# A change to a kernel

A Trainium2 kernel in raw Bass. Each change is traced through the code before it is run; then its result is given, and at the end why.

## The inputs

From the reference program:

~~~python
kernel_name = 'mk_perceiver_d2_seqx_r4_2c8ace'
~~~

The reference program's inputs, by name, type and shape:

~~~text
x: float32 [1, 128, 256]
ctx_768: float32 [1, 12544, 192]
mask_1x1xSxS2_bk0: bool [1, 1, 128, 12544]
L0_xattn_Wq: float32 [256, 256]
L0_xattn_bq: float32 [256]
L0_xattn_Wk: float32 [192, 256]
L0_xattn_bk: float32 [256]
L0_xattn_Wv: float32 [192, 256]
L0_xattn_bv: float32 [256]
L0_xattn_Wo: float32 [256, 256]
L0_xattn_bo: float32 [256]
L0_attn_Wk: float32 [64, 256]
L0_attn_Wv: float32 [64, 256]
L0_attn_Wq: float32 [64, 256]
L0_attn_Wg: float32 [1, 256]
L0_attn_bg: float32 [1]
L0_attn_Wo: float32 [256, 64]
L0_ffn_W1: float32 [1024, 256]
L0_ffn_b1: float32 [1024]
L0_ffn_W2: float32 [256, 1024]
L0_ffn_b2: float32 [256]
L1_xattn_ln_gamma: float32 [256]
L1_xattn_ln_beta: float32 [256]
L1_xattn_Wq: float32 [256, 1024]
L1_xattn_Wkv: float32 [192, 2048]
L1_xattn_Wo: float32 [1024, 256]
L1_xattn_bo: float32 [256]
L1_attn_Wq: float32 [256, 256]
L1_attn_Wk: float32 [256, 256]
L1_attn_Wv: float32 [256, 256]
L1_attn_Wo: float32 [256, 256]
L1_attn_alibi_slopes: float32 [16]
L1_attn_power: float32 [1]
L1_ffn_packed_weight: int32 [16384]
L1_ffn_weight_scale: float32 [1]
L1_ffn_bias: float32 [256]
~~~

## The kernel

This version passes the check below. Parts that the changes do not touch are left out, as marked.

~~~python
from contextlib import ExitStack
import numpy as np
import concourse.bass as bass
from concourse import mybir
F32 = mybir.dt.float32
F32R = mybir.dt.float32r
BF16 = mybir.dt.bfloat16
I32 = mybir.dt.int32
U8 = mybir.dt.uint8
ALU = mybir.AluOpType
ACT = mybir.ActivationFunctionType
AX_X = mybir.AxisListType.X
AX_XY = mybir.AxisListType.XY
P = 128
T = 128
C = 256
CKV = 192
S2 = 12544
H = 16
HQ = H * T
D0 = C // H
D1 = 64
INNER = H * D1
M0 = 64
FF = 4 * C
CH = 896
NCH = S2 // CH
TPC = CH // P
NB = CH // 2
HALVES = 2 * TPC
GROUPS = H // 2
NSUP = NCH // 2
WARM_UP = 4
TURN_WARM = 12
UNIT = 2 * P
NUNIT = S2 // UNIT
OUTER = 7
INNER_UNITS = NUNIT // OUTER
GROUP = 4
GK = GROUP * UNIT
NGROUP = 14
QUARTERS = 4
CLAMP = 10000.0
EPS_LN = 1e-5
BIG = 1.0e30
K_ID, K_TRI, K_ONE, K_DIST, K_SEL, K_HEAD = 0, 128, 256, 384, 512, 640
K_PAR = 648
K_COUNT = 650
K_HOT = 714
K_END = 745
R_BV0, R_BO0, R_B2, R_BO1, R_FB = range(5)
W_AH, W_AL, W_BH, W_BL = range(4)
X_AH, X_AL, X_B = range(3)
PAIRS = [(W_AH, X_AH), (W_AL, X_AH), (W_AH, X_AL), (W_BH, X_B), (W_BL, X_B)]
LIST = [["K0", "F", "K1", "S", "K2", "K3", "W", "m", "m", "m", "V0", "V1", "m", "m", "V2", "V3", "m", "m"]]
LIST += [["S", "m", "m", "m", "W", "m", "m"]] * 5
LIST += [["W", "R0", "R1", "V4", "V5", "V6", "R2", "R3", "L", "", "", "S"]]
UNITS = 2 * H
def steps():
    out, n, m = [], 0, 0
    for items in LIST:
        row = []
        for item in items:
            if item in ("S", "W"):
                row.append((item, 0, None))
                continue
            kind, i = item[:1], int(item[1:] or 0)
            if kind == "m":
                i, m = m, m + 1
            if kind:
                row.append((kind, i, n))
            n += 1
        out.append(row)
    return out, n
STEPS, USES = steps()
BANKS = 3
USED_BY = {n: (kind, i) for row in STEPS for kind, i, n in row if n is not None}
assert USES % BANKS == 0
def use_bank(n):
    return 5 + n % BANKS
def bank_of(kind, i):
    return use_bank(next(n for n, use in USED_BY.items() if use == (kind, i)))
def user_before(n):
    at = n - BANKS
    while at % USES not in USED_BY:
        at -= BANKS
    kind, i = USED_BY[at % USES]
    return kind, i, at < 0
# ... lines 89 to 91 left out
TURNS = ["x0", "o0", "x1", "x2", "x3", "x4", "o4", "x5"]
def turn(tag):
    return TURNS.index(tag) + 1
class Signals(dict):
# ... lines 96 to 98 left out
    def __missing__(self, name):
        self[name] = self.ctx.enter_context(self.nc.semaphore(name))
        return self[name]
def perceiver(nc, a, out):
    with ExitStack() as ctx:
        S = Signals(nc, ctx)
        def sb(name, shape, dt=F32):
            return ctx.enter_context(nc.sbuf_tensor(name, shape, dt))
        ps = ctx.enter_context(nc.psum_tensor("ps", [P, 8, 512], F32))
        raw = sb("raw", [P, 2, CH])
        ct = sb("ct", [P, 2, 3, CH], F32R)
        khl = sb("khl", [P, 2, 2, CH], F32R)
        ks = sb("ks", [P, 2 * GROUPS * CH], F32R)
        qp = sb("qp", [P, 2, 2, T], F32R)
        dm = sb("dm", [P, 2, 4, T], F32R)
# ... lines 114 to 118 left out
        pr = sb("pr", [P, 4, 1024])
# ... lines 120 to 123 left out
        wv0 = sb("wv0", [P, 4, C], F32R)
# ... lines 125 to 148 left out
        nsel = sb("nsel", [P, P], F32R)
# ... lines 150 to 155 left out
        cu2 = sb("cu2", [P, H, 2])
# ... lines 157 to 162 left out
        large = sb("large", [P, 1])
        clipf = sb("clipf", [1, 1], I32)
        cnt = sb("cnt", [P, 64])
# ... lines 166 to 169 left out
        wsum = sb("wsum", [P, 2])
# ... lines 171 to 174 left out
        on = sb("on", [P, C])
# ... lines 176 to 197 left out
        fb = wraw_flat[:, 0:512].rearrange("p (h j) -> p h j", h=H)
# ... lines 199 to 208 left out
        ones = con[:, K_ONE:K_ONE + P]
        dist = con[:, K_DIST:K_DIST + P]
        headsel = con[:, K_HEAD:K_HEAD + 8]
        def bank(b, n=1):
            return ps[:, b:b + n, :].rearrange("p b n -> p (b n)")
        ctx_t = a["ctxT"]
        rows_d = nc.dram_tensor("maxima", (1, HQ), F32, kind="Internal").ap()
# ... lines 216 to 342 left out
        def _(pool):
            pool.sem_inc(S["e0_lo"], 1)
# ... lines 345 to 359 left out
            def split_lo0(c, b):
                pool.wait_ge(S["e0_hi"], c + 1)
                pool.wait_ge(S["e0_lo"], c + 1)
                nc.gpsimd.tensor_tensor(ct[:, b, X_AL, :], raw[:, 0, :], ct[:, b, X_AH, :].bitcast(F32),
                                        ALU.subtract).then_inc(S["e0_alo"], 1)
                pool.wait_ge(S["e0_alo"], c + 1)
                nc.gpsimd.tensor_tensor(ct[64:P, b, X_B, :], raw[64:P, 1, :],
                                        ct[64:P, b, X_B, :].bitcast(F32), ALU.subtract
                                        ).then_inc(S["e0_lo"], 1)
            def spread_half(c, b):
                pool.wait_ge(S["e0_chain"], 8 * c + 3)
                pool.wait_ge(S["e0_row"], 4 * c)
                carry_waits()
                nc.gpsimd.tensor_tensor(dm[:, :, :, :].rearrange("p k j q -> p (k j) q"),
                                        ident.unsqueeze(1).to_broadcast([P, 8, T]),
                                        mr[:, b, 0:8].bitcast(F32).unsqueeze(2).to_broadcast([P, 8, T]), ALU.mult
                                        ).then_inc(S["e0_dm_half"], 1)
            split_lo0(0, 0)
            pool.wait_ge(S["e0_lo"], 2)
            nc.gpsimd.memset(ks[96:P, 0:GROUPS * CH].bitcast(F32), 1.0).then_inc(S["ks_ones"], 1)
            pool.wait_ge(S["ks_ones"], 1)
            pool.wait_ge(S["qs_rows"], 192)
            spread_half(0, 0)
            pool.wait_ge(S["e0_dm_half"], 1)
            split_lo0(1, 1)
            pool.wait_ge(S["e0_lo"], 3)
# ... lines 386 to 388 left out
            while width > 1:
# ... lines 390 to 392 left out
                pool.wait_ge(S["mask_halved"], n)
            nc.gpsimd.memset(ks[96:P, GROUPS * CH:].bitcast(F32), 1.0).then_inc(S["ks_ones"], 1)
            pool.wait_ge(S["ks_ones"], 2)
            with pool.Fori(2, NCH, 2) as c:
                for b in range(2):
                    spread_half(c + b - 1, 1 - b)
                    split_lo0(c + b, b)
            spread_half(NCH - 1, 1)
            pool.wait_ge(S["e0_dm_half"], NCH)
            pool.wait_ge(S["thr"], 1)
            pool.wait_ge(S["ld_ffw"], 32)
            pool.wait_ge(S["e0_lo"], NCH + 1)
            for n in range(4):
                w, k = ffw[:, 1024 * n:1024 * n + 1024], n // 2
# ... lines 407 to 474 left out
        def _(act):
            act.sem_inc(S["e0_exp"], 2)
# ... lines 477 to 489 left out
            def split_hi0(c, b, half=None):
                if half != 1:
                    act.wait_ge(S["e0_raw"], 48 * (c + 1))
                    act.wait_ge(S["e0_vproj"], TPC * (c - 1))
                    nc.scalar.copy(ct[:, b, X_AH, :], raw[:, 0, :])
                if half != 0:
                    nc.scalar.copy(ct[:, b, X_B, :], raw[:, 1, :]).then_inc(S["e0_hi"], 1)
            def key_block_hi(c, i):
                t, n = i // 2, i % 2
                act.wait_ge(S["e0_kproj"], 4 * c + i + 1)
                nc.scalar.activation(khl[:, 0, t, n * NB:(n + 1) * NB], ps[:, bank_of("K", i), 0:NB], ACT.Identity,
                                     bias=bk0[:, t:t + 1]).then_inc(S["e0_khi"], 1)
            def value_tile(c, b, t):
                act.wait_ge(S["e0_vproj"], TPC * c + t + 1)
                nc.scalar.copy(v17_v[:, b, t, :, 0:D0],
                               ps[:, bank_of("V", t), 0:C].rearrange("p (h d) -> p h d", h=H)).then_inc(S["e0_v"], 1)
            def max_row(c, i):
                act.wait_ge(S["e0_row"], 4 * c + i + 1)
                nc.scalar.copy(qs[96:P, 512 * i:512 * i + 512], ps[96:P, bank_of("R", i), :]).then_inc(S["e0_top"], 1)
            def fall_spread(c):
                act.wait_ge(S["e0_fall"], c + 1)
                act.wait_ge(S["e0_factor"], c)
                nc.scalar.activation(fb, fall[:, :].unsqueeze(2).to_broadcast([P, H, 32]), ACT.Exp
                                     ).then_inc(S["e0_spread"], 1)
            def factor_copy(c):
                act.wait_ge(S["e0_factor"], c + 1)
                act.wait_ge(S["e0_scaled"], c)
                nc.scalar.copy(fs, ps[:, bank_of("F", 0), :]).then_inc(S["e0_factor_sb"], 1)
            act.wait_ge(S["e0_raw"], 48)
            nc.scalar.copy(ct[:, 0, X_AH, :], raw[:, 0, :])
            nc.scalar.copy(ct[:, 0, X_B, :], raw[:, 1, :]).then_inc(S["e0_hi"], 1)
            for i in range(4):
                key_block_hi(0, i)
            act.wait_ge(S["v_ones"], 2)
            for t in range(4):
                value_tile(0, 0, t)
            act.wait_ge(S["e0_raw"], 96)
            nc.scalar.copy(ct[:, 1, X_AH, :], raw[:, 0, :])
            nc.scalar.copy(ct[:, 1, X_B, :], raw[:, 1, :]).then_inc(S["e0_hi"], 1)
            for i in range(2):
                max_row(0, i)
            for t in range(4, TPC):
                value_tile(0, 0, t)
            for i in range(2, 4):
                max_row(0, i)
            fall_spread(0)
            def exponentials(c, b, t):
                for u in (2 * t, 2 * t + 1):
                    g = HALVES * c + u
                    act.wait_ge(S["e0_ok"], g + 1)
                    act.wait_ge(S["e0_score"], g + 29)
                    act.wait_ge(S["e0_pv"], g + 11)
                    nc.scalar.activation(pr[:, (HALVES * b + u) % 4, :], bank(2 * (u % 2), 2), ACT.Exp
                                         ).then_inc(S["e0_exp"], 1)
            exponentials(0, 0, 0)
            def chunk0(c, b, i2, nxt=True, split=True):
                for t in range(TPC):
                    for kind, i, n in STEPS[t]:
                        if kind == "S" and t < TPC - 1:
                            exponentials(c, b, t + 1)
                        elif kind == "F":
                            factor_copy(c)
                        elif not nxt:
                            continue
                        elif kind == "S":
                            fall_spread(c + 1)
                            exponentials(c + 1, 1 - b, 0)
                        elif kind == "K":
                            if i == 0:
                                act.wait_ge(S[f"e0_keys{b}"], 192 * (i2 + 1))
                                act.wait_ge(S["e0_head"], UNITS * (c + 1))
                            key_block_hi(c + 1, i)
                        elif kind == "V":
                            if i == 0:
                                act.wait_ge(S["e0_pv"], HALVES * (c + 1))
                            value_tile(c + 1, 1 - b, i)
                        elif kind == "R":
                            if i % 2 == 0:
                                act.wait_ge(S["e0_score"], HALVES * (c + 1) + 27 + i // 2)
                                act.wait_ge(S["e0_row_out"], 16 * (c + 1))
                            max_row(c + 1, i)
                    if split and t == 0:
                        split_hi0(c + 2, b)
# ... lines 573 to 575 left out
            chunk0(NCH - 2, 0, NSUP - 1, split=False)
            chunk0(NCH - 1, 1, NSUP - 1, nxt=False, split=False)
            act.wait_ge(S["e0_pv"], HALVES * NCH + 14)
            nc.scalar.copy(oacc[:, :, :].rearrange("p a q -> p (a q)"), ps[:, 4, :]).then_inc(S["o0_read"], 1)
            def onT_copy(tag):
                transposed(tag, ps[:, 0, 0:2 * T], onT[:, :, :].rearrange("p k t -> p (k t)"))
# ... lines 582 to 671 left out
        def _(dve):
            V = nc.vector
# ... lines 674 to 718 left out
            V.tensor_copy(nsel[:, :], con[:, K_SEL:K_SEL + P]).then_inc(S["nsel"], 1)
# ... lines 720 to 729 left out
            dve.sem_inc(S["qp"], 1)
# ... lines 731 to 734 left out
            def key_block_lo(c, i):
                t, n = i // 2, i % 2
                dve.wait_ge(S["e0_khi"], 4 * c + i + 1)
                V.scalar_tensor_tensor(khl[:, 1, t, n * NB:(n + 1) * NB], ps[:, bank_of("K", i), 0:NB],
                                       bk0[:, t:t + 1], khl[:, 0, t, n * NB:(n + 1) * NB].bitcast(F32),
                                       ALU.add, ALU.subtract).then_inc(S["e0_klo"], 1)
            def unit_max(c, m, n):
                h, half = unit_of(m)[4], unit_of(m)[3]
                if m % 16 == 0:
                    dve.wait_ge(S["e0_chain"], 8 * c)
                dve.wait_ge(S["e0_head"], UNITS * c + m + 1)
                V.tensor_reduce(cu2[:, h, half:half + 1], ps[:, use_bank(n), 0:NB], AX_X, ALU.max
                                ).then_inc(S["e0_red"], 1)
            def half_maxima(c, b, z):
                part = slice(8 * z, 8 * z + 8)
                done = 8 * c + 3 * z
                dve.wait_ge(S["e0_red"], UNITS * c + 16 * z + 16)
                V.tensor_tensor(cm[:, part], cu2[:, part, 0], cu2[:, part, 1], ALU.max).then_inc(S["e0_chain"], 1)
                dve.wait_ge(S["e0_chain"], done + 1)
                V.tensor_tensor(mx[:, part], mx[:, part], cm[:, part], ALU.max).then_inc(S["e0_chain"], 1)
                dve.wait_ge(S["e0_chain"], done + 2)
                V.tensor_scalar(mr[:, b, part], mx[:, part], CLAMP, -CLAMP, ALU.min, ALU.max
                                ).then_inc(S["e0_chain"], 1)
                if z == 0:
                    return
                dve.wait_ge(S["e0_chain"], done + 3)
                dve.wait_ge(S["e0_row"], 4 * c + 2 * z)
                V.tensor_tensor(dm[:, :, :, :].rearrange("p k j q -> p (k j) q"),
                                ident.unsqueeze(1).to_broadcast([P, 8, T]),
                                mr[:, b, part].bitcast(F32).unsqueeze(2).to_broadcast([P, 8, T]), ALU.mult
                                ).then_inc(S["e0_dm"], 1)
            def after_maxima(c, b):
                done = 8 * c + 6
                V.tensor_reduce(peak[:, :], mr[:, b, :].bitcast(F32), AX_X, ALU.max, apply_absolute_value=True
                                ).then_inc(S["e0_chain"], 1)
                dve.wait_ge(S["e0_spread"], c)
                V.tensor_tensor(fall[:, :], mr[:, 1 - b, :].bitcast(F32), mr[:, b, :].bitcast(F32), ALU.subtract
                                ).then_inc(S["e0_fall"], 1)
                dve.wait_ge(S["e0_chain"], done + 1)
                dve.wait_ge(S["e0_flag"], c)
                V.tensor_scalar(large[:, :], peak[:, :], 0.9 * CLAMP, None, ALU.is_ge).then_inc(S["e0_chain"], 1)
                dve.wait_ge(S["e0_chain"], done + 2)
                dve.sem_inc(S["e0_large"], 1)
            def clip_flag(c):
                dve.wait_ge(S["e0_flag"], c + 1)
                V.tensor_scalar(clipf[:, :], ps[0:1, bank_of("L", 0), 0:1], 0.5, None, ALU.is_gt
                                ).then_inc(S["e0_clipf"], 1)
                dve.wait_ge(S["e0_clipf"], c + 1)
                dve.sem_inc(S["carried_clip"], 1)
                return dve.value_load(clipf[0:1, 0:1], min_val=0, max_val=1)
            def prepare(c, b, t, flag):
                for kind, i, n in STEPS[t]:
                    if kind == "S" and (t < TPC - 1 or c < NCH):
                        clip(c - 1 + (t + 1) // TPC, (t + 1) % TPC, flag)
                    elif c == NCH:
                        if kind == "K" and i == 1:
                            rescale(c - 1)
                    elif kind == "K":
                        key_block_lo(c, i)
                        if i == 1 and c > 0:
                            rescale(c - 1)
                    elif kind == "m":
                        unit_max(c, i, n)
                        if i == 18:
                            half_maxima(c, b, 0)
                        if i == UNITS - 1:
                            half_maxima(c, b, 1)
                            after_maxima(c, b)
                    elif kind == "L":
                        flag = clip_flag(c)
                        with dve.If(flag < 1):
                            dve.sem_inc(S["e0_ok"], HALVES)
                            dve.sem_inc(S["clip_min"], HALVES)
                            dve.sem_inc(S["clip_max"], HALVES)
                return flag
            def rescale(c):
                dve.wait_ge(S["e0_factor_sb"], c + 1)
                dve.wait_ge(S["e0_pv"], HALVES * c + 14)
                V.tensor_tensor(ps[:, 4, :], ps[:, 4, :], fs, ALU.mult).then_inc(S["e0_scaled"], 1)
            def clip_half(c, u):
                k, z = HALVES * c + u, u % 2
                s = bank(2 * z, 2)
                if u == 0:
                    dve.wait_ge(S["e0_nm"], 16 * c + 16)
                dve.wait_ge(S["e0_score"], k + 29)
                V.scalar_tensor_tensor(s, nm[:, 1024 * z:1024 * z + 1024], CLAMP, s, ALU.add, ALU.min
                                       ).then_inc(S["clip_min"], 1)
                dve.wait_ge(S["clip_min"], k + 1)
                V.scalar_tensor_tensor(s, nm[:, 1024 * z:1024 * z + 1024], -CLAMP, s, ALU.add, ALU.max
                                       ).then_inc(S["clip_max"], 1)
                dve.wait_ge(S["clip_max"], k + 1)
                dve.sem_inc(S["e0_ok"], 1)
            def clip(c, t, flag):
                if flag is not None:
                    with dve.If(flag > 0):
                        clip_half(c, 2 * t)
                        clip_half(c, 2 * t + 1)
            flag = None
            for c in range(-1, NCH):
                for t in range(TPC):
                    flag = prepare(c + 1, (c + 1) % 2, t, flag)
                    if c == NCH - 1 and t == 0:
                        dve.wait_ge(S["ld_ffw"], 32)
                        for k in range(2):
                            V.tensor_reduce(wsum[:, k:k + 1], ffw[:, 2048 * k:2048 * k + 2048], AX_X, ALU.add,
                                            apply_absolute_value=True).then_inc(S["wsum"], 1)
                if c == 1:
                    dve.wait_ge(S["mask_halved"], 5)
                    words = mflat4[:, :].rearrange("p (u w) -> p u w", w=UNIT // 4)
                    V.tensor_reduce(cnt[:, 0:NUNIT], words[:, :, 0:2], AX_X, ALU.max).then_inc(S["mask_any"], 1)
# ... lines 845 to 1078 left out
        def _(pe):
            mm = nc.tensor.matmul
            pe.sem_inc(S["e0_score"], 28)
# ... lines 1082 to 1106 left out
            def bank_free(c, n):
                kind, i, earlier = user_before(n)
                x = c - 1 if earlier else c
                if kind == "K":
                    pe.wait_ge(S["e0_klo"], 4 * x + i + 1)
                elif kind == "F":
                    pe.wait_ge(S["e0_factor_sb"], c)
                elif kind == "m":
                    pe.wait_ge(S["e0_red"], UNITS * x + i + 1)
                elif kind == "V":
                    pe.wait_ge(S["e0_v"], TPC * x + i + 1)
                elif kind == "R":
                    pe.wait_ge(S["e0_top"], 4 * x + i + 1)
                elif kind == "L":
                    pe.wait_ge(S["e0_clipf"], x + 1)
            def project0(c, b, i, n):
                t, half = i // 2, i % 2
                if i == 0:
                    pe.wait_ge(S["e0_lo"], c + 2)
                dst = ps[:, use_bank(n), 0:NB]
                for j, (w, xx) in enumerate(PAIRS):
                    last = mm(dst, wk0[:, w, t * P:(t + 1) * P], ct[:, b, xx, half * NB:(half + 1) * NB],
                              start=(j == 0), stop=(j == 4))
                last.then_inc(S["e0_kproj"], 1)
            def values0(c, b, t, n):
                for j, (w, xx) in enumerate(PAIRS):
                    last = mm(ps[:, use_bank(n), 0:C], ct[:, b, xx, t * P:(t + 1) * P], wv0[:, w, :],
                              start=(j == 0), stop=(j == 4))
                last.then_inc(S["e0_vproj"], 1)
            def unit_scores(c, m, n):
                t, r, e, half, h = unit_of(m)
                if m % 16 == 0:
                    pe.wait_ge(S["e0_khi"], 4 * c + 2 * t + 2)
                part = slice(32 * r, 32 * r + 32)
                mm(ps[:, use_bank(n), 0:NB], qp[part, t, e, :], khl[part, 0, t, half * NB:(half + 1) * NB],
                   start=True, stop=True).then_inc(S["e0_head"], 1)
            def minus_max_row(c, i, n):
                if i // 2 == 0:
                    pe.wait_ge(S["e0_dm_half"], c + 1)
                else:
                    pe.wait_ge(S["e0_dm"], c + 1)
                mm(ps[:, use_bank(n), :], nsel[:, :], dm[:, i % 2, :, :].rearrange("p j q -> p (j q)"),
                   start=True, stop=True).then_inc(S["e0_row"], 1)
            def factors(c, n):
                pe.wait_ge(S["e0_spread"], c + 1)
                for k in range(4):
                    last = mm(ps[:, use_bank(n), k * T:(k + 1) * T], fb[:, 4 * k:4 * k + 4, :].rearrange("p h j -> p (h j)"),
                              ident, start=True, stop=True)
                last.then_inc(S["e0_factor"], 1)
            def large_sum(c, n):
                pe.wait_ge(S["e0_large"], c + 1)
                mm(ps[:, use_bank(n), 0:1], ones, large[:, :], start=True, stop=True).then_inc(S["e0_flag"], 1)
            def tile(c, b, count, t, ones=2):
                for z in range(2):
                    if t == 0:
                        pe.wait_ge(S["ks_ones"], ones)
                        pe.wait_ge(S[f"e0_keys{b}"], 192 * count)
                        pe.wait_ge(S["e0_top"], 4 * c + 2 * z + 2)
                    scores0(c, b, 2 * t + z)
            def weigh_tile(c, b, t):
                if t == 0:
                    pe.wait_ge(S["e0_scaled"], c + 1)
                for z in range(2):
                    weigh0(c, b, 2 * t + z)
            def step0(c, b, count, t, first=False, only=None):
                x, xb = c + 1, 1 - b
                for kind, i, n in STEPS[t]:
                    if kind == "S" and not first:
                        if t < TPC - 1:
                            tile(c, b, count, t + 1)
                        elif only is None:
                            tile(c + 1, 1 - b, count + b, 0)
                    elif kind == "W" and not first:
                        weigh_tile(c, b, t)
                    elif kind not in "SW":
                        prepare(x, xb, kind, i, n, first, only)
            def prepare(c, b, kind, i, n, first, only):
                if only and kind not in only or first and kind == "F":
                    return
                if not (first and n < BANKS):
                    if first and user_before(n)[0] == "F":
                        pass
                    else:
                        bank_free(c, n)
                if kind == "K":
                    project0(c, b, i, n)
                elif kind == "F":
                    factors(c - 1, n)
                elif kind == "m":
                    unit_scores(c, i, n)
                elif kind == "V":
                    values0(c, b, i, n)
                elif kind == "R":
                    minus_max_row(c, i, n)
                elif kind == "L":
                    large_sum(c, n)
            def scores0(c, b, u):
                z, t = u % 2, u // 2
                pe.wait_ge(S["e0_exp"], HALVES * c + u + 1)
                for k in range(4):
                    gg = 4 * z + k
                    last = mm(ps[:, 2 * z + k // 2, (k % 2) * 256:(k % 2) * 256 + 256],
                              ks_v[:, b, gg, t * P:(t + 1) * P], qs[:, gg * 256:gg * 256 + 256],
                              start=True, stop=True)
                last.then_inc(S["e0_score"], 1)
            def weigh0(c, b, u):
                z, t = u % 2, u // 2
                pe.wait_ge(S["e0_exp"], HALVES * c + u + 3)
                pe.wait_ge(S["e0_v"], TPC * c + t + 1)
                for k in range(8):
                    h = 8 * z + k
                    j = h % 4
                    last = mm(ps[32 * j:32 * j + 17, 4, (h // 4) * T:(h // 4 + 1) * T],
                              v17_v[:, b, t, h, :], pr[:, (HALVES * b + u) % 4, k * T:(k + 1) * T],
                              start=False, stop=True, skip_group_check=True)
                last.then_inc(S["e0_pv"], 1)
            pe.wait_ge(S["w0_lo"], 1)
            pe.wait_ge(S["qp"], 1)
            pe.wait_ge(S["zero"], 1)
            mm(ps[:, 4, :], zero[:, 0:P], zero[:, :], start=True, stop=True).then_inc(S["e0_pv"], 14)
            pe.wait_ge(S["nsel"], 1)
            for t in range(TPC):
                step0(-1, 1, None, t, first=True)
            pe.wait_ge(S["qs_rows"], 192)
            tile(0, 0, 1, 0, ones=1)
            with pe.Fori(0, (NCH - 2) // 2) as i2:
                for b in range(2):
                    for t in range(TPC):
                        step0(2 * i2 + b, b, i2 + 1, t)
            for t in range(TPC):
                step0(NCH - 2, 0, NSUP, t)
            for t in range(TPC):
                step0(NCH - 1, 1, NSUP, t, only="F")
                if t == 1:
                    pe.wait_ge(S["e0_red"], UNITS * NCH)
                    pe.wait_ge(S["e0_top"], 4 * NCH)
                    pe.wait_ge(S["e0_v"], TPC * NCH)
                    pe.wait_ge(S["e0_clipf"], NCH)
                    pe.wait_ge(S["mask_any"], 1)
                    mm(ps[0:NUNIT, 5, 4:5], cnt[:, 0:NUNIT], ones[:, 0:1], start=True, stop=True)
                    pe.wait_ge(S["wsum"], 2)
                    mm(ps[:, 5, 2:4], ones, wsum[:, :], start=True, stop=True).then_inc(S["sums_ps"], 1)
# ... lines 1249 to 1469 left out
def kernel(**inputs):
# ... lines 1471 to 1474 left out
    def row(v):
        return v.reshape(1, -1)
# ... lines 1477 to 1518 left out
    a = {k: nc.dram_tensor("in_" + k, v.shape, mybir.dt.from_np(v.dtype), kind="ExternalInput").ap()
         for k, v in feed.items()}
    out = nc.dram_tensor("out", (1, T, C), F32, kind="ExternalOutput").ap()
# ... lines 1522 to 1525 left out
~~~

## The check

Each version is built for the chip and then run in the instruction-level simulator with its race detector on. The run must end, and the outputs must be finite and agree with the reference within bounds. A version can fail by a data race, a semaphore race, a deadlock, NaN or inf, wrong values, a read of memory that it has not written, or a refusal by the build. The simulator fills memory that was never written with NaN and refuses most reads of bytes that still belong to an earlier tile.

## Change 1, to the kernel above

~~~diff
--- before.py
+++ after.py
@@ -52,40 +52,60 @@
 W_AH, W_AL, W_BH, W_BL = range(4)
 X_AH, X_AL, X_B = range(3)
 PAIRS = [(W_AH, X_AH), (W_AL, X_AH), (W_AH, X_AL), (W_BH, X_B), (W_BL, X_B)]
-LIST = [["K0", "F", "K1", "S", "K2", "K3", "W", "m", "m", "m", "V0", "V1", "m", "m", "V2", "V3", "m", "m"]]
-LIST += [["S", "m", "m", "m", "W", "m", "m"]] * 5
-LIST += [["W", "R0", "R1", "V4", "V5", "V6", "R2", "R3", "L", "", "", "S"]]
+ORDER = (
+    "F V V X S W S u0 u1 m m W H H S W S u0 u1 m m W V S W S u0 u1 m m W V S W S u0 u1 m m W V S W S "
+    "u0 u1 m m W K S W S u0 u1 m m W R R V K u0 u1 m m W W V K K R R L E u0 u1 m m S S "
+).split()
+EARLY_KEYS, EARLY_UNITS = 4, 4
 UNITS = 2 * H
-def steps():
-    out, n, m = [], 0, 0
-    for items in LIST:
-        row = []
-        for item in items:
-            if item in ("S", "W"):
-                row.append((item, 0, None))
-                continue
-            kind, i = item[:1], int(item[1:] or 0)
-            if kind == "m":
-                i, m = m, m + 1
-            if kind:
-                row.append((kind, i, n))
-            n += 1
-        out.append(row)
-    return out, n
-STEPS, USES = steps()
-BANKS = 3
-USED_BY = {n: (kind, i) for row in STEPS for kind, i, n in row if n is not None}
-assert USES % BANKS == 0
-def use_bank(n):
-    return 5 + n % BANKS
+def order():
+    out, seen, uses = [], dict.fromkeys("SWKVRmHFXEL", 0), 0
+    for word in ORDER:
+        kind = "m" if word[0] == "u" else word[0]
+        ring = 5 + uses % 3
+        uses += word[0] in "mKVRFL_"
+        if kind == "_":
+            continue
+        n = seen[kind]
+        seen[kind] = n + 1
+        if kind == "S":
+            later, i = divmod(n + 2, HALVES)
+            banks = (2 * (i % 2), 2 * (i % 2) + 1)
+        elif kind == "W":
+            later, i, banks = 0, n, ()
+        elif kind == "K":
+            later, i = divmod(n + EARLY_KEYS, 4)
+            later, banks = later + 1, (ring,)
+        elif kind == "m":
+            later, i = divmod(n + EARLY_UNITS, UNITS)
+            later, banks = later + 1, (int(word[1]),) if word[0] == "u" else (ring,)
+        elif kind in "FX":
+            later, i, banks = int(seen["W"] > 0), 0, (ring,) if kind == "F" else ()
+        elif kind == "H":
+            later, i, banks = 2, n, ()
+        else:
+            later, i, banks = 1, n, () if kind == "E" else (ring,)
+        out.append((kind, i, banks, later))
+    assert uses % 3 == 0
+    return out
+STEPS = order()
+USERS = {b: [at for at, step in enumerate(STEPS) if b in step[2]] for b in (0, 1, 2, 3, 5, 6, 7)}
+def done_in(c):
+    return [(at, kind, i, banks, later) for at, (kind, i, banks, later) in enumerate(STEPS)
+            if not isinstance(c, int) or 0 <= c + later < NCH]
+def user_before(c, at, b):
+    users, back = USERS[b], 0
+    k = users.index(at)
+    while not isinstance(c, int) or c - back >= -2:
+        k -= 1
+        if k < 0:
+            k, back = len(users) - 1, back + 1
+        kind, i, _, later = STEPS[users[k]]
+        if not isinstance(c, int) or 0 <= c - back + later < NCH:
+            return kind, i, later - back
+    return None
 def bank_of(kind, i):
-    return use_bank(next(n for n, use in USED_BY.items() if use == (kind, i)))
-def user_before(n):
-    at = n - BANKS
-    while at % USES not in USED_BY:
-        at -= BANKS
-    kind, i = USED_BY[at % USES]
-    return kind, i, at < 0
+    return next(banks[0] for k, n, banks, _ in STEPS if (k, n) == (kind, i))
 def unit_of(m):
     t, r, e, n = m // 16, m % 4, m // 4 % 2, m // 8 % 2
     return t, r, e, n, 8 * t + 2 * r + e
@@ -378,11 +398,11 @@
             pool.wait_ge(S["e0_lo"], 2)
             nc.gpsimd.memset(ks[96:P, 0:GROUPS * CH].bitcast(F32), 1.0).then_inc(S["ks_ones"], 1)
             pool.wait_ge(S["ks_ones"], 1)
+            split_lo0(1, 1)
+            pool.wait_ge(S["e0_lo"], 3)
             pool.wait_ge(S["qs_rows"], 192)
             spread_half(0, 0)
             pool.wait_ge(S["e0_dm_half"], 1)
-            split_lo0(1, 1)
-            pool.wait_ge(S["e0_lo"], 3)
             pool.wait_ge(S["ld_mask"], 16)
             words = mflat4[:, :].rearrange("p (u w) -> p u w", w=UNIT // 4)
             width, n = UNIT // 8, 0
@@ -395,8 +415,9 @@
             pool.wait_ge(S["ks_ones"], 2)
             with pool.Fori(2, NCH, 2) as c:
                 for b in range(2):
+                    split_lo0(c + b, b)
+                    pool.wait_ge(S["e0_lo"], c + b + 2)
                     spread_half(c + b - 1, 1 - b)
-                    split_lo0(c + b, b)
             spread_half(NCH - 1, 1)
             pool.wait_ge(S["e0_dm_half"], NCH)
             pool.wait_ge(S["thr"], 1)
@@ -487,12 +508,13 @@
                 last = nc.scalar.copy(w[:, W_BH, :], wraw[:, i, 1, :])
             last.then_inc(S["w0_hi"], 1)
             xnT_copy("x0")
-            def split_hi0(c, b, half=None):
-                if half != 1:
+            def split_hi0(c, b, i):
+                if i == 0:
                     act.wait_ge(S["e0_raw"], 48 * (c + 1))
-                    act.wait_ge(S["e0_vproj"], TPC * (c - 1))
+                    if not isinstance(c, int) or c > 1:
+                        act.wait_ge(S["e0_vproj"], TPC * (c - 1))
                     nc.scalar.copy(ct[:, b, X_AH, :], raw[:, 0, :])
-                if half != 0:
+                else:
                     nc.scalar.copy(ct[:, b, X_B, :], raw[:, 1, :]).then_inc(S["e0_hi"], 1)
             def key_block_hi(c, i):
                 t, n = i // 2, i % 2
@@ -515,66 +537,47 @@
                 act.wait_ge(S["e0_factor"], c + 1)
                 act.wait_ge(S["e0_scaled"], c)
                 nc.scalar.copy(fs, ps[:, bank_of("F", 0), :]).then_inc(S["e0_factor_sb"], 1)
-            act.wait_ge(S["e0_raw"], 48)
-            nc.scalar.copy(ct[:, 0, X_AH, :], raw[:, 0, :])
-            nc.scalar.copy(ct[:, 0, X_B, :], raw[:, 1, :]).then_inc(S["e0_hi"], 1)
-            for i in range(4):
-                key_block_hi(0, i)
-            act.wait_ge(S["v_ones"], 2)
-            for t in range(4):
-                value_tile(0, 0, t)
-            act.wait_ge(S["e0_raw"], 96)
-            nc.scalar.copy(ct[:, 1, X_AH, :], raw[:, 0, :])
-            nc.scalar.copy(ct[:, 1, X_B, :], raw[:, 1, :]).then_inc(S["e0_hi"], 1)
-            for i in range(2):
-                max_row(0, i)
-            for t in range(4, TPC):
-                value_tile(0, 0, t)
-            for i in range(2, 4):
-                max_row(0, i)
-            fall_spread(0)
-            def exponentials(c, b, t):
-                for u in (2 * t, 2 * t + 1):
-                    g = HALVES * c + u
-                    act.wait_ge(S["e0_ok"], g + 1)
-                    act.wait_ge(S["e0_score"], g + 29)
-                    act.wait_ge(S["e0_pv"], g + 11)
-                    nc.scalar.activation(pr[:, (HALVES * b + u) % 4, :], bank(2 * (u % 2), 2), ACT.Exp
-                                         ).then_inc(S["e0_exp"], 1)
-            exponentials(0, 0, 0)
-            def chunk0(c, b, i2, nxt=True, split=True):
-                for t in range(TPC):
-                    for kind, i, n in STEPS[t]:
-                        if kind == "S" and t < TPC - 1:
-                            exponentials(c, b, t + 1)
-                        elif kind == "F":
-                            factor_copy(c)
-                        elif not nxt:
-                            continue
-                        elif kind == "S":
-                            fall_spread(c + 1)
-                            exponentials(c + 1, 1 - b, 0)
-                        elif kind == "K":
-                            if i == 0:
-                                act.wait_ge(S[f"e0_keys{b}"], 192 * (i2 + 1))
-                                act.wait_ge(S["e0_head"], UNITS * (c + 1))
-                            key_block_hi(c + 1, i)
-                        elif kind == "V":
-                            if i == 0:
-                                act.wait_ge(S["e0_pv"], HALVES * (c + 1))
-                            value_tile(c + 1, 1 - b, i)
-                        elif kind == "R":
-                            if i % 2 == 0:
-                                act.wait_ge(S["e0_score"], HALVES * (c + 1) + 27 + i // 2)
-                                act.wait_ge(S["e0_row_out"], 16 * (c + 1))
-                            max_row(c + 1, i)
-                    if split and t == 0:
-                        split_hi0(c + 2, b)
+            def exponentials(c, b, u):
+                g = HALVES * c + u
+                act.wait_ge(S["e0_ok"], g + 1)
+                act.wait_ge(S["e0_score"], g + 29)
+                act.wait_ge(S["e0_pv"], g + 11)
+                nc.scalar.activation(pr[:, (HALVES * b + u) % 4, :], bank(2 * (u % 2), 2), ACT.Exp
+                                     ).then_inc(S["e0_exp"], 1)
+            def chunk0(c, b, c2):
+                for at, kind, i, banks, later in done_in(c):
+                    x, xb, x2 = c + later, (b + later) % 2, c2 + (b + later) // 2
+                    if kind == "S":
+                        exponentials(x, xb, i)
+                    elif kind == "F":
+                        factor_copy(x)
+                    elif kind == "E":
+                        fall_spread(x)
+                    elif kind == "H":
+                        split_hi0(x, xb, i)
+                    elif kind == "K":
+                        if i % 2 == 0 and (not isinstance(c, int) or x > 0):
+                            act.wait_ge(S[f"e0_keys{1 - xb}"], 192 * (x2 + xb))
+                            act.wait_ge(S["e0_head"], UNITS * (x - 1) + 8 * i + 16)
+                        key_block_hi(x, i)
+                    elif kind == "V":
+                        if i == 0 and (not isinstance(c, int) or x > 0):
+                            act.wait_ge(S["e0_pv"], HALVES * x)
+                        elif i == 0:
+                            act.wait_ge(S["v_ones"], 2)
+                        value_tile(x, xb, i)
+                    elif kind == "R":
+                        if i % 2 == 0 and (not isinstance(c, int) or x > 0):
+                            act.wait_ge(S["e0_score"], HALVES * x + 27 + i // 2)
+                            act.wait_ge(S["e0_row_out"], 16 * x)
+                        max_row(x, i)
+            chunk0(-2, 0, -1)
+            chunk0(-1, 1, -1)
             with act.Fori(0, (NCH - 2) // 2) as i2:
                 for b in range(2):
                     chunk0(2 * i2 + b, b, i2)
-            chunk0(NCH - 2, 0, NSUP - 1, split=False)
-            chunk0(NCH - 1, 1, NSUP - 1, nxt=False, split=False)
+            chunk0(NCH - 2, 0, NSUP - 1)
+            chunk0(NCH - 1, 1, NSUP - 1)
             act.wait_ge(S["e0_pv"], HALVES * NCH + 14)
             nc.scalar.copy(oacc[:, :, :].rearrange("p a q -> p (a q)"), ps[:, 4, :]).then_inc(S["o0_read"], 1)
             def onT_copy(tag):
@@ -743,7 +746,7 @@
                 if m % 16 == 0:
                     dve.wait_ge(S["e0_chain"], 8 * c)
                 dve.wait_ge(S["e0_head"], UNITS * c + m + 1)
-                V.tensor_reduce(cu2[:, h, half:half + 1], ps[:, use_bank(n), 0:NB], AX_X, ALU.max
+                V.tensor_reduce(cu2[:, h, half:half + 1], ps[:, n, 0:NB], AX_X, ALU.max
                                 ).then_inc(S["e0_red"], 1)
             def half_maxima(c, b, z):
                 part = slice(8 * z, 8 * z + 8)
@@ -782,31 +785,6 @@
                 dve.wait_ge(S["e0_clipf"], c + 1)
                 dve.sem_inc(S["carried_clip"], 1)
                 return dve.value_load(clipf[0:1, 0:1], min_val=0, max_val=1)
-            def prepare(c, b, t, flag):
-                for kind, i, n in STEPS[t]:
-                    if kind == "S" and (t < TPC - 1 or c < NCH):
-                        clip(c - 1 + (t + 1) // TPC, (t + 1) % TPC, flag)
-                    elif c == NCH:
-                        if kind == "K" and i == 1:
-                            rescale(c - 1)
-                    elif kind == "K":
-                        key_block_lo(c, i)
-                        if i == 1 and c > 0:
-                            rescale(c - 1)
-                    elif kind == "m":
-                        unit_max(c, i, n)
-                        if i == 18:
-                            half_maxima(c, b, 0)
-                        if i == UNITS - 1:
-                            half_maxima(c, b, 1)
-                            after_maxima(c, b)
-                    elif kind == "L":
-                        flag = clip_flag(c)
-                        with dve.If(flag < 1):
-                            dve.sem_inc(S["e0_ok"], HALVES)
-                            dve.sem_inc(S["clip_min"], HALVES)
-                            dve.sem_inc(S["clip_max"], HALVES)
-                return flag
             def rescale(c):
                 dve.wait_ge(S["e0_factor_sb"], c + 1)
                 dve.wait_ge(S["e0_pv"], HALVES * c + 14)
@@ -824,16 +802,31 @@
                                        ).then_inc(S["clip_max"], 1)
                 dve.wait_ge(S["clip_max"], k + 1)
                 dve.sem_inc(S["e0_ok"], 1)
-            def clip(c, t, flag):
-                if flag is not None:
-                    with dve.If(flag > 0):
-                        clip_half(c, 2 * t)
-                        clip_half(c, 2 * t + 1)
             flag = None
-            for c in range(-1, NCH):
-                for t in range(TPC):
-                    flag = prepare(c + 1, (c + 1) % 2, t, flag)
-                    if c == NCH - 1 and t == 0:
+            for c in range(-2, NCH):
+                for at, kind, i, banks, later in done_in(c):
+                    ch = c + later
+                    if kind == "S":
+                        with dve.If(flag > 0):
+                            clip_half(ch, i)
+                    elif kind == "K":
+                        key_block_lo(ch, i)
+                    elif kind == "X":
+                        rescale(ch)
+                    elif kind == "m":
+                        unit_max(ch, i, banks[0])
+                        if i == 18:
+                            half_maxima(ch, ch % 2, 0)
+                        if i == UNITS - 1:
+                            half_maxima(ch, ch % 2, 1)
+                            after_maxima(ch, ch % 2)
+                    elif kind == "L":
+                        flag = clip_flag(ch)
+                        with dve.If(flag < 1):
+                            dve.sem_inc(S["e0_ok"], HALVES)
+                            dve.sem_inc(S["clip_min"], HALVES)
+                            dve.sem_inc(S["clip_max"], HALVES)
+                    if c == NCH - 1 and (kind, i) == ("S", 3):
                         dve.wait_ge(S["ld_ffw"], 32)
                         for k in range(2):
                             V.tensor_reduce(wsum[:, k:k + 1], ffw[:, 2048 * k:2048 * k + 2048], AX_X, ALU.add,
@@ -1104,33 +1097,42 @@
                     mm(dst, wq0[:, k, t * P:(t + 1) * P], xnT[:, k, :], start=(k == 0), stop=False)
                 last = mm(dst, wq0[0:1, 2, t * P:(t + 1) * P], ones[0:1, :], start=False, stop=True)
             last.then_inc(S["qs_ps"], 1)
-            def bank_free(c, n):
-                kind, i, earlier = user_before(n)
-                x = c - 1 if earlier else c
-                if kind == "K":
-                    pe.wait_ge(S["e0_klo"], 4 * x + i + 1)
-                elif kind == "F":
-                    pe.wait_ge(S["e0_factor_sb"], c)
-                elif kind == "m":
-                    pe.wait_ge(S["e0_red"], UNITS * x + i + 1)
-                elif kind == "V":
-                    pe.wait_ge(S["e0_v"], TPC * x + i + 1)
-                elif kind == "R":
-                    pe.wait_ge(S["e0_top"], 4 * x + i + 1)
-                elif kind == "L":
-                    pe.wait_ge(S["e0_clipf"], x + 1)
+            def bank_free(c, at, banks):
+                waited = []
+                for b in banks:
+                    user = user_before(c, at, b)
+                    if user is None or user in waited:
+                        continue
+                    waited.append(user)
+                    kind, i, later = user
+                    x = c + later
+                    if kind == "S":
+                        pe.wait_ge(S["e0_exp"], HALVES * x + i + 3)
+                    elif kind == "K":
+                        pe.wait_ge(S["e0_klo"], 4 * x + i + 1)
+                    elif kind == "F":
+                        assert later >= 0
+                        pe.wait_ge(S["e0_factor_sb"], x + 1)
+                    elif kind == "m":
+                        pe.wait_ge(S["e0_red"], UNITS * x + i + 1)
+                    elif kind == "V":
+                        pe.wait_ge(S["e0_v"], TPC * x + i + 1)
+                    elif kind == "R":
+                        pe.wait_ge(S["e0_top"], 4 * x + i + 1)
+                    elif kind == "L":
+                        pe.wait_ge(S["e0_clipf"], x + 1)
             def project0(c, b, i, n):
                 t, half = i // 2, i % 2
                 if i == 0:
                     pe.wait_ge(S["e0_lo"], c + 2)
-                dst = ps[:, use_bank(n), 0:NB]
+                dst = ps[:, n, 0:NB]
                 for j, (w, xx) in enumerate(PAIRS):
                     last = mm(dst, wk0[:, w, t * P:(t + 1) * P], ct[:, b, xx, half * NB:(half + 1) * NB],
                               start=(j == 0), stop=(j == 4))
                 last.then_inc(S["e0_kproj"], 1)
             def values0(c, b, t, n):
                 for j, (w, xx) in enumerate(PAIRS):
-                    last = mm(ps[:, use_bank(n), 0:C], ct[:, b, xx, t * P:(t + 1) * P], wv0[:, w, :],
+                    last = mm(ps[:, n, 0:C], ct[:, b, xx, t * P:(t + 1) * P], wv0[:, w, :],
                               start=(j == 0), stop=(j == 4))
                 last.then_inc(S["e0_vproj"], 1)
             def unit_scores(c, m, n):
@@ -1138,71 +1140,26 @@
                 if m % 16 == 0:
                     pe.wait_ge(S["e0_khi"], 4 * c + 2 * t + 2)
                 part = slice(32 * r, 32 * r + 32)
-                mm(ps[:, use_bank(n), 0:NB], qp[part, t, e, :], khl[part, 0, t, half * NB:(half + 1) * NB],
+                mm(ps[:, n, 0:NB], qp[part, t, e, :], khl[part, 0, t, half * NB:(half + 1) * NB],
                    start=True, stop=True).then_inc(S["e0_head"], 1)
             def minus_max_row(c, i, n):
                 if i // 2 == 0:
                     pe.wait_ge(S["e0_dm_half"], c + 1)
                 else:
                     pe.wait_ge(S["e0_dm"], c + 1)
-                mm(ps[:, use_bank(n), :], nsel[:, :], dm[:, i % 2, :, :].rearrange("p j q -> p (j q)"),
+                mm(ps[:, n, :], nsel[:, :], dm[:, i % 2, :, :].rearrange("p j q -> p (j q)"),
                    start=True, stop=True).then_inc(S["e0_row"], 1)
             def factors(c, n):
                 pe.wait_ge(S["e0_spread"], c + 1)
                 for k in range(4):
-                    last = mm(ps[:, use_bank(n), k * T:(k + 1) * T], fb[:, 4 * k:4 * k + 4, :].rearrange("p h j -> p (h j)"),
+                    last = mm(ps[:, n, k * T:(k + 1) * T], fb[:, 4 * k:4 * k + 4, :].rearrange("p h j -> p (h j)"),
                               ident, start=True, stop=True)
                 last.then_inc(S["e0_factor"], 1)
             def large_sum(c, n):
                 pe.wait_ge(S["e0_large"], c + 1)
-                mm(ps[:, use_bank(n), 0:1], ones, large[:, :], start=True, stop=True).then_inc(S["e0_flag"], 1)
-            def tile(c, b, count, t, ones=2):
-                for z in range(2):
-                    if t == 0:
-                        pe.wait_ge(S["ks_ones"], ones)
-                        pe.wait_ge(S[f"e0_keys{b}"], 192 * count)
-                        pe.wait_ge(S["e0_top"], 4 * c + 2 * z + 2)
-                    scores0(c, b, 2 * t + z)
-            def weigh_tile(c, b, t):
-                if t == 0:
-                    pe.wait_ge(S["e0_scaled"], c + 1)
-                for z in range(2):
-                    weigh0(c, b, 2 * t + z)
-            def step0(c, b, count, t, first=False, only=None):
-                x, xb = c + 1, 1 - b
-                for kind, i, n in STEPS[t]:
-                    if kind == "S" and not first:
-                        if t < TPC - 1:
-                            tile(c, b, count, t + 1)
-                        elif only is None:
-                            tile(c + 1, 1 - b, count + b, 0)
-                    elif kind == "W" and not first:
-                        weigh_tile(c, b, t)
-                    elif kind not in "SW":
-                        prepare(x, xb, kind, i, n, first, only)
-            def prepare(c, b, kind, i, n, first, only):
-                if only and kind not in only or first and kind == "F":
-                    return
-                if not (first and n < BANKS):
-                    if first and user_before(n)[0] == "F":
-                        pass
-                    else:
-                        bank_free(c, n)
-                if kind == "K":
-                    project0(c, b, i, n)
-                elif kind == "F":
-                    factors(c - 1, n)
-                elif kind == "m":
-                    unit_scores(c, i, n)
-                elif kind == "V":
-                    values0(c, b, i, n)
-                elif kind == "R":
-                    minus_max_row(c, i, n)
-                elif kind == "L":
-                    large_sum(c, n)
+                mm(ps[:, n, 0:1], ones, large[:, :], start=True, stop=True).then_inc(S["e0_flag"], 1)
             def scores0(c, b, u):
                 z, t = u % 2, u // 2
-                pe.wait_ge(S["e0_exp"], HALVES * c + u + 1)
                 for k in range(4):
                     gg = 4 * z + k
                     last = mm(ps[:, 2 * z + k // 2, (k % 2) * 256:(k % 2) * 256 + 256],
@@ -1225,27 +1182,51 @@
             pe.wait_ge(S["zero"], 1)
             mm(ps[:, 4, :], zero[:, 0:P], zero[:, :], start=True, stop=True).then_inc(S["e0_pv"], 14)
             pe.wait_ge(S["nsel"], 1)
-            for t in range(TPC):
-                step0(-1, 1, None, t, first=True)
-            pe.wait_ge(S["qs_rows"], 192)
-            tile(0, 0, 1, 0, ones=1)
+            def chunk0(c, b, c2):
+                for at, kind, i, banks, later in done_in(c):
+                    x, xb, x2 = c + later, (b + later) % 2, c2 + (b + later) // 2
+                    bank_free(c, at, banks)
+                    if kind == "S":
+                        if i < 2:
+                            first = isinstance(c, int) and x == 0
+                            if first:
+                                pe.wait_ge(S["qs_rows"], 192)
+                            pe.wait_ge(S["ks_ones"], 1 if first else 2)
+                            pe.wait_ge(S[f"e0_keys{xb}"], 192 * (x2 + 1))
+                            pe.wait_ge(S["e0_top"], 4 * x + 2 * i + 2)
+                        scores0(x, xb, i)
+                    elif kind == "W":
+                        if i == 0:
+                            pe.wait_ge(S["e0_scaled"], x + 1)
+                        weigh0(x, xb, i)
+                    elif kind == "K":
+                        project0(x, xb, i, banks[0])
+                    elif kind == "F":
+                        factors(x, banks[0])
+                    elif kind == "m":
+                        unit_scores(x, i, banks[0])
+                    elif kind == "V":
+                        values0(x, xb, i, banks[0])
+                    elif kind == "R":
+                        minus_max_row(x, i, banks[0])
+                    elif kind == "L":
+                        large_sum(x, banks[0])
+                    if isinstance(c, int) and c == NCH - 1 and (kind, i) == ("W", 3):
+                        pe.wait_ge(S["e0_red"], UNITS * NCH)
+                        pe.wait_ge(S["e0_top"], 4 * NCH)
+                        pe.wait_ge(S["e0_v"], TPC * NCH)
+                        pe.wait_ge(S["e0_clipf"], NCH)
+                        pe.wait_ge(S["mask_any"], 1)
+                        mm(ps[0:NUNIT, 5, 4:5], cnt[:, 0:NUNIT], ones[:, 0:1], start=True, stop=True)
+                        pe.wait_ge(S["wsum"], 2)
+                        mm(ps[:, 5, 2:4], ones, wsum[:, :], start=True, stop=True).then_inc(S["sums_ps"], 1)
+            chunk0(-2, 0, -1)
+            chunk0(-1, 1, -1)
             with pe.Fori(0, (NCH - 2) // 2) as i2:
                 for b in range(2):
-                    for t in range(TPC):
-                        step0(2 * i2 + b, b, i2 + 1, t)
-            for t in range(TPC):
-                step0(NCH - 2, 0, NSUP, t)
-            for t in range(TPC):
-                step0(NCH - 1, 1, NSUP, t, only="F")
-                if t == 1:
-                    pe.wait_ge(S["e0_red"], UNITS * NCH)
-                    pe.wait_ge(S["e0_top"], 4 * NCH)
-                    pe.wait_ge(S["e0_v"], TPC * NCH)
-                    pe.wait_ge(S["e0_clipf"], NCH)
-                    pe.wait_ge(S["mask_any"], 1)
-                    mm(ps[0:NUNIT, 5, 4:5], cnt[:, 0:NUNIT], ones[:, 0:1], start=True, stop=True)
-                    pe.wait_ge(S["wsum"], 2)
-                    mm(ps[:, 5, 2:4], ones, wsum[:, :], start=True, stop=True).then_inc(S["sums_ps"], 1)
+                    chunk0(2 * i2 + b, b, i2)
+            chunk0(NCH - 2, 0, NSUP - 1)
+            chunk0(NCH - 1, 1, NSUP - 1)
             pe.wait_ge(S["thr"], 1)
             mm(ps[0:NUNIT, 7, 256:257], tri[0:NUNIT, 0:NUNIT], kept[0:NUNIT, 0:1], start=True, stop=True)
             mm(ps[0:1, 7, 258:259], kept[0:NUNIT, 0:1], ones[0:NUNIT, 0:1], start=True, stop=True
~~~

### Trace

1. Hunks in order.
- `LIST`/`steps` become `ORDER`/`order()`. There are new `USERS`, `done_in` and `user_before`. PSUM banks 0 to 3 and 5 to 7 are now tracked, `u0`/`u1` put score units in banks 0 and 1, and K of chunk c+2 and units 0..3 of chunk c+2 move into body c.
- Pool: `split_lo0` goes ahead of `qs_rows`/`spread_half` in the prologue and in the loop, with an added `e0_lo` wait.
- Activation queue: `split_hi0` takes an index, and one `chunk0` runs from c=-2. The K waits on `e0_keys*` and `e0_head` change.
- Vector queue: one flat loop from -2. `rescale` becomes item X and the clip runs per half.
- PE: `bank_free` covers S; `scores0` loses its `e0_exp` wait; `chunk0` replaces `step0`/`tile`/`prepare`.

2. Count of `ORDER`. S: 14, giving i=2..13 of chunk c and i=0,1 of c+1. W 14, K 4, V 7, R 4, H 2. Units: 8 groups of 4 = 32, the first 28 being i=4..31 of c+1 and the last four i=0..3 of c+2. Ring uses: 16 m + 4 K + 7 V + 4 R + F + L = 33, so `assert uses % 3 == 0` holds. Banks: F 5, V0 6, V1 7, K0 6, K1 6, K2 7, K3 5, R0 6, R1 7, R2 6, R3 7, L 5, last two m 6 and 7. PE takes `banks[0]` and the readers take `bank_of`, both from the same list.

3. Prologue. Body -2 keeps only later 2: H0, H1, K0..3 and m0..3 of chunk 0. Body -1 adds V, m4..31, R, L, E, S0, S1 of chunk 0 and H, K, m0..3 of chunk 1. On the vector queue, is `flag` None when read? The first S in body -1 follows L, so it is set. Parities: `chunk0(-1, 1, -1)` gives S x=0, xb=0, x2=0, hence `e0_keys0` >= 192, which is chunk 0.

4. Does removing `e0_exp` from `scores0` open the banks? S i=2 in body c: bank 0's previous user is S i=0 of body c-1, (S,0,later 0), so the wait is `14c+3`. `e0_exp` starts at 2, so that is exp u=0. For S i=5 on banks 2 and 3 the user is i=3: `14c+6`, exactly the old `u+1`. For S i=4 the users are u0 and u1, so two `e0_red` waits; those units had themselves waited for exp i=2. Closed.

5. Body 0 inside the `Fori` uses structural predecessors. Its first users look back at S0/S1, L, m2 and m3 of body -1, all really issued there. In body 13 the skipped units make S i=4 find S i=2. F in body 13 finds L (`e0_clipf` 14). In body -1 the first m on bank 5 skips F and finds K3, `e0_klo` >= 4. F's own successor is the m in the same body, so `later >= 0`.

6. Are khl slots overwritten early? K0 of x=c+2 is taken after 20 units (i=4..23); the wait is `32(x-1)+16`, covering all units of t=0. K2 waits for `32(x-1)+32`, and 28 units of body c (i up to 31) precede it. The stack readers: x=1 waits `e0_keys0` 192; x=2 gives xb=0, x2=1, `e0_keys1` 192; x=3 gives `e0_keys0` 384. These are chunks 0, 1, 2. The low half is ordered behind `e0_khi`, which follows these waits.

7. Is ks overwritten early by the stacking DMA of chunk x? Its issuer is left out. K1(x) on the activation queue follows the exponential of i=13 of chunk x-2, which waited for that last score. So any stack step waiting for `e0_klo` >= 4x+2 lies after the old chunk's scores.

8. Is ct overwritten early? `split_hi0(c+2)` waits `e0_vproj` >= 7(c+1), all V of chunk c. For x=1 the omitted wait would be 0. Pool's low split follows `e0_hi`. K0 waits `e0_lo` >= x+2, and pool now does split(x) before spread(x-1), so the K ahead of R on PE does not wait behind spread(x-1). `spread_half(0)` needs `e0_chain` 3, from unit 18 in body -1, ahead of K on PE. No cycle.

9. V of chunk c+1: `e0_pv` >= 14(c+1) is met after all W of chunk c-1, given the initial 14; the v17 slot was last read there. Exponential g needs pv g+11, that is W of g-4. For i=13 this is W9, issued before S10. For u=0 of c+1 it is W10. Both precede on PE.

10. Maxima. unit 0 of c+2 on the vector queue waits `e0_chain` >= 8(c+2), and 3+3+1+1 increments of chunk c+1 were issued at its unit 31 just before. cu2 is therefore free. dm: second half waits `e0_row` 4c+2, and R0, R1 precede group 7. qs rows: R0 waits score 14x+27, u=12 of x-1; S11 (i=13) precedes R on PE.

11. Factors. E(c+1) waits factor c+1, F in body c; `rescale(c)` waits factor copy and pv 14c+14; W0 waits `e0_scaled`. In body 13 the sums go to bank 5 after W3: factor copy is implied by `e0_scaled`, and the others by the listed waits. `wsum` comes at S i=3 on the vector queue, ahead of anything dependent on PE's later work.

12. Clipping. S of chunk c uses the flag of the previous body's L; S0/S1 of c+1 come after the new L. Each half increments `e0_ok` in order, or L adds 14 at once after the prior chunk's halves. No deadlock with units, since the vector queue takes S before the units that wait for its exp.

13. Banks 0 and 1 are now written in body -2, before `qs_rows` 192. `user_before` returns None there. Who last read those banks in the query projection? That code is left out; PE does wait `qp`, `w0_lo` and `zero`. Nothing printed shows a pending reader.

14. The queue order of the loads, stack DMAs and row output, `carry_waits`, `stack_keys` and `link` are left out. A stack DMA queued behind the row output of its own chunk would now hang, but no printed line shows that.

15. Weighing: no printed fault. The riskiest access is the unit matmul into banks 0 and 1 between score halves, closed by `pe.wait_ge(S["e0_exp"], HALVES * x + i + 3)` and by `e0_red` before the next S. The residual risk is in the unseen prologue and DMA queues. The forecast is a pass.

Verdict before the run: it passes the check (chance of passing: 73 in 100).

### Result

The version passed the check.

## Why change 1 passed

A near version failed with a data race:

~~~text
RaceCondition: Serialization hazard (Pool instruction with Q7 core 0 reading SBUF partitions 64-79 then Pool instruction with Q7 core 4 reading SBUF partitions 64-79): the earlier instruction is Pool instruction #24 and engine Pool is only synchronized with Pool instructions through #23 when the current instruction issues; two Q7 cores both reading, or both writing, the same 16 SBUF partitions at the same time can corrupt data and hang the Pool engine (seen on trn2 hardware). Make the Pool engine wait for the earlier instruction's completion before it issues the current one.
Earlier instruction:
[cut]
~~~

From that version to this one:

~~~diff
--- before.py
+++ after.py
@@ -417,4 +417,5 @@
                 for b in range(2):
                     split_lo0(c + b, b)
+                    pool.wait_ge(S["e0_lo"], c + b + 2)
                     spread_half(c + b - 1, 1 - b)
             spread_half(NCH - 1, 1)
~~~

On Pool the easiest break is the reordered loop. `split_lo0` ends with an instruction on `64:P`. Counted from that start, Q7 core 0 serves partitions 64-79. `spread_half` starts at partition 0, so core 4 serves 64-79. The message states the rule: two cores must not both read the same 16 partitions unordered. The Trainium skill's GPSIMD page adds that consecutive Pool instructions are no barrier between cores.

The added `pool.wait_ge(S["e0_lo"], c + b + 2)` closes it. `e0_lo` starts at 1 and each split adds 1, so after the split of x = c+b it reaches exactly x+2.

Without that line the near version raced, core 0 then core 4 on 64-79. The pair is likely the `64:P` subtract and `spread_half` in the loop; their code is cut from the message.

The old order needed no such wait. `spread_half(x)` followed the split of x, and its `e0_chain` wait of 8x+3 implied maxima, units and keys of x, and `project0` waits for `e0_lo` >= x+2. Now `spread_half(x-1)` follows the split of x, and the chain of x-1 says nothing about that split. The prologue keeps `pool.wait_ge(S["e0_lo"], 3)` between the two.

On a chip. No chip run of this version is shown, and a pass in the simulator leaves that open.

The trace in hindsight. The forecast was right, but no step closed the hazard that the near version met. Step 1 lists "an added `e0_lo` wait". Step 8 treats the new Pool order only for cycles and ct reuse, never for which core serves 64-79. Steps 4 to 6 carry the PSUM and khl risks, and their bank numbers and waits recount correctly.

Step 10 is false in "3+3+1+1 increments of chunk c+1 were issued at its unit 31": the first 3 are issued at unit 18, only 3+1+1 at unit 31. The total of 8 stands. Step 2 is loose in "the readers take `bank_of`": `unit_max` is given `banks[0]`, and the exponentials and the clip use `bank(...)`; the bank numbers still agree.

Steps 13 and 14 rest on left-out lines. The pass settles in the simulator their doubts about earlier readers of banks 0 and 1 and about a hang in the stack DMA order.

To carry over. When Pool instructions are reordered, list each operand's start partition; where neighbours start differently and share partitions, find the wait that orders them, including one that was only implied through other engines in the old order.
